# A change to a kernel

A Trainium2 kernel in Tile for eight cores. Each change is traced through the code before it is run; then its result is given, and at the end why.

## The inputs

From the reference program:

~~~python
kernel_name = 'mk_adaln_d1_jaxref_r4_ea7bb2'
~~~

The reference program's inputs, by name, type and shape, before any split over the cores:

~~~text
L0_attn_X: bfloat16 [2, 2048, 1024]
L0_attn_Wq: bfloat16 [1024, 1024]
L0_attn_Wk: bfloat16 [1024, 256]
L0_attn_Wv: bfloat16 [1024, 256]
L0_attn_Wo: bfloat16 [1024, 1024]
L0_ffn_W: bfloat16 [1024, 1024]
L0_ffn_b: bfloat16 [1024]
L0_ffn_A: bfloat16 [64, 1024]
L0_ffn_B: bfloat16 [1024, 64]
L0_ffn_gate_w: bfloat16 [4, 1024]
L0_ffn_gate_b: bfloat16 [4]
L0_c: bfloat16 [2, 1024]
L0_wmod: bfloat16 [1024, 6144]
~~~

## The kernel

This version passes the check below.

~~~python
import numpy as np
import ml_dtypes
from concourse import mybir
import concourse.bass as bass
from concourse.replica_groups import get_dma_mask_from_physical
from concourse.libnrt import logical_to_physical_core_id, CoreAddress
F32 = mybir.dt.float32
F16 = mybir.dt.float16
BF = mybir.dt.bfloat16
I32 = mybir.dt.int32
AF = mybir.ActivationFunctionType
ALU = mybir.AluOpType
AX = mybir.AxisListType
ET = mybir.EngineType
GROUP = [list(range(8))]
SCALE = float(1.0 / np.sqrt(np.float32(32.0)))
SHIFT = 60.0
NKM = 64
def wait(ns):
    return -ns
GAP = wait(1000)
UNIT = 64.0
DEN_OK = 1e30
BUDGET = {0: 800, 1: 650, 2: 650, 3: 650}
def input_shard_spec():
    return {}
def _tables():
    half = 16
    inv = 1.0 / (10000.0 ** (np.arange(half, dtype=np.float64) / half))
    pos = np.arange(2048, dtype=np.float64)
    ang = pos[:, None] * inv[None, :]
    cos, sin = np.cos(ang), np.sin(ang)
    kt = np.concatenate([cos, -sin, sin], axis=1).reshape(16, 128, 48).astype(np.float32)
    m = np.arange(128) % 16
    qc = cos[:, m].reshape(16, 128, 128).transpose(0, 2, 1)
    qs = sin[:, m].reshape(16, 128, 128).transpose(0, 2, 1)
    qt = np.stack([qc, qs], axis=2).astype(np.float16)
    return kt, qt
def _consts():
    ident = np.eye(128)
    rot = np.zeros((128, 128))
    for blk in range(4):
        for m in range(16):
            rot[blk * 32 + m + 16, blk * 32 + m] = -1.0
            rot[blk * 32 + m, blk * 32 + m + 16] = 1.0
    c16 = np.concatenate([ident, rot], axis=1).astype(np.float16)
    q = np.arange(128)[:, None]
    k = np.arange(128)[None, :]
    mask = np.where(k > q, -1e30, 0.0)
    kk, qq = np.arange(128)[:, None], np.arange(128)[None, :]
    tri = np.where(kk > qq, 0.0, 3e38)
    cbf = np.concatenate([ident, mask, tri], axis=1).astype(ml_dtypes.bfloat16)
    return c16, cbf
def kernel(tc, ins, outs):
    nc = tc.nc
    V, G, A, T = nc.vector, nc.gpsimd, nc.scalar, nc.tensor
    X = ins["L0_attn_X"]
    out = outs[0]
    kt_np, qt_np = _tables()
    c16_np, cbf_np = _consts()
    kt_d = nc.inline_tensor(kt_np, "ktab")
    qt_d = nc.inline_tensor(qt_np, "qtab")
    c16_d = nc.inline_tensor(c16_np, "c16")
    cbf_d = nc.inline_tensor(cbf_np, "cbf")
    CH = [(0, 0), (0, 1), (1, 0), (1, 1)]
    with tc.sbuf_pool(name="cst", bufs=1) as cp, tc.sbuf_pool(name="wrk", bufs=2) as wp, \
            tc.psum_pool(name="psS", bufs=2) as psS, tc.psum_pool(name="psO", bufs=1) as psO, \
            tc.psum_pool(name="psW", bufs=3) as psW, tc.manual_schedule():
        QC = 225
        def psw(shape, dt, name):
            return psW.tile(shape, dt, name=name, tag="W")
        pid = nc.sync.partition_id()
        c_raw = cp.tile([16, 128], BF, name="c_raw")
        A.dma_start(out=c_raw[:], in_=ins["L0_c"][:, :].rearrange("b (k f) -> (b k) f", f=128))
        c16 = cp.tile([128, 256], F16, name="c16t")
        A.dma_start(out=c16[:], in_=c16_d[:, :])
        xs = {i: cp.tile([128, 1024], BF, name=f"x{i}") for i in range(4)}
        def load_x(i):
            b, hf = CH[i]
            nc.sync.dma_start(out=xs[i][:], in_=X[b, bass.ds(hf * 1024 + pid * 128, 128), :])
        wm = cp.tile([128, 8, 6, 128], BF, name="wm")
        wmv = ins["L0_wmod"][:, :].rearrange("(k p) (s f) -> p k s f", p=128, s=6)
        def load_wm(s):
            nc.sync.dma_start(out=wm[:, :, s, :], in_=wmv[:, :, s, bass.ds(pid * 128, 128)])
        load_wm(0)
        load_wm(1)
        load_x(0)
        Wkv = cp.tile([128, 8, 512], BF, name="Wkv")
        nc.sync.dma_start(out=Wkv[:, :, 0:256], in_=ins["L0_attn_Wk"][:, :].rearrange("(k p) f -> p k f", p=128))
        Wq = cp.tile([128, 8, 1024], BF, name="Wq")
        ktab = {hf: cp.tile([128, 48], F32, name=f"ktab{hf}") for hf in range(2)}
        qtab = {hf: cp.tile([128, 2, 128], F16, name=f"qtab{hf}") for hf in range(2)}
        cbf = cp.tile([128, 384], BF, name="cbft")
        Wraw = cp.tile([128, 8, 1024], BF, name="Wraw")
        Wo = cp.tile([128, 8, 1024], BF, name="Wo")
        agr = cp.tile([68, 1024], BF, name="agr")
        Br = cp.tile([128, 8, 64], BF, name="Br")
        BT = cp.tile([65, 1024], BF, name="BT")
        gbrow = cp.tile([1, 68], BF, name="gbrow")
        def load_tab(hf):
            nc.sync.dma_start(out=ktab[hf][:], in_=kt_d[bass.ds(hf * 8 + pid, 1), :, :].rearrange("o p f -> (o p) f"))
            nc.sync.dma_start(out=qtab[hf][:], in_=qt_d[bass.ds(hf * 8 + pid, 1), :, :, :].rearrange("o p c t -> (o p) c t"))
        def load_first():
            G.memset(Wkv[0:1, 0:1, 256:257], 0.0)
            load_tab(0)
            nc.sync.dma_start(out=Wkv[:, :, 256:512], in_=ins["L0_attn_Wv"][:, :].rearrange("(k p) f -> p k f", p=128))
            wqv = ins["L0_attn_Wq"][:, :].rearrange("(k p) f -> p k f", p=128)
            G.memset(Wq[0:1, 0:1, 0:1], 0.0)
            for h in range(2):
                nc.sync.dma_start(out=Wq[:, :, h * 512:h * 512 + 512], in_=wqv[:, :, h * 512:h * 512 + 512])
            load_x(1)
            nc.sync.dma_start(out=cbf[:], in_=cbf_d[:, :])
            load_tab(1)
        wv_ = ins["L0_ffn_W"][:, :].rearrange("(k p) f -> p k f", p=128)
        def load_w():
            G.memset(Wraw[0:1, 0:4:2, 0:1], 0.0)
            for h in range(2):
                nc.sync.dma_start(out=Wraw[:, h * 2:h * 2 + 2, :], in_=wv_[:, h * 2:h * 2 + 2, :])
        def load_rest():
            def held(t):
                V.memset(t, 0.0)
            for i in (2, 3):
                held(xs[i][0:1, 0:1])
                load_x(i)
            for h in (2, 3):
                held(Wraw[0:1, h * 2, 0:1])
                nc.sync.dma_start(out=Wraw[:, h * 2:h * 2 + 2, :], in_=wv_[:, h * 2:h * 2 + 2, :])
            yield GAP
            fill.done.add("ldw")
            for s in (2, 3, 4, 5):
                held(wm[0:1, 0, s, 0:1])
                load_wm(s)
                yield GAP
            held(agr[0:1, 0:1])
            nc.sync.dma_start(out=agr[0:64, :], in_=ins["L0_ffn_A"][:, :])
            nc.sync.dma_start(out=agr[64:68, :], in_=ins["L0_ffn_gate_w"][:, :])
            nc.sync.dma_start(out=Br[:], in_=ins["L0_ffn_B"][:, :].rearrange("(k p) f -> p k f", p=128))
            nc.sync.dma_start(out=BT[64:65, :], in_=ins["L0_ffn_b"][:].unsqueeze(0))
            nc.sync.dma_start(out=gbrow[:, 64:68], in_=ins["L0_ffn_gate_b"][:].unsqueeze(0))
            yield GAP
            wo_ = ins["L0_attn_Wo"][:, :].rearrange("(k p) f -> p k f", p=128)
            for h in range(4):
                held(Wo[0:1, h * 2, 0:1])
                nc.sync.dma_start(out=Wo[:, h * 2:h * 2 + 2, :], in_=wo_[:, h * 2:h * 2 + 2, :])
                yield GAP
        id16 = c16[:, 0:128]
        rot16 = c16[:, 128:256]
        idbf = cbf[:, 0:128]
        mask128 = cbf[:, 128:256]
        maskbf = cbf[:, 128:128 + NKM]
        tri4 = cbf[:, 256:384].unsqueeze(1).to_broadcast([128, 4, 128])
        ones16 = cp.tile([128, 128], F16, name="ones16")
        V.memset(ones16[:], 1.0)
        V.memset(gbrow[:], 0.0)
        def warm(n):
            p = psw([128, 256], F32, "warm")
            for _ in range(2 * n):
                T.matmul(p[:], lhsT=ones16[:], rhs=c16[:], start=True, stop=True)
        QaB = [cp.tile([128, 2, 2, 512], F16, name=f"Qa{i}") for i in range(3)]
        KaB = [cp.tile([128, 2, 2048], F16, name=f"Ka{b}") for b in range(2)]
        send = cp.tile([128, 8, QC], F16, name="send")
        G.memset(send[:, :, 160:193], 0.0)
        G.memset(send[:, :, 160:161], UNIT)
        G.memset(send[:, :, 192:193], 1.0)
        def zero_q(i, p, eng):
            rows = slice(32 + 64 * p, 64 + 64 * p)
            zero(QaB[i][rows].rearrange("p u s t -> p (u s t)"), rows, eng)
        def zero_k(b, p, eng):
            rows = slice(64 - 64 * p, 128 - 64 * p)
            zero(KaB[b][rows, p, :], rows, eng)
        def zero(t, rows, eng):
            if eng is G:
                G.memset(t, 0.0)
            else:
                A.activation(t, ones16[rows, 0:1].to_broadcast([rows.stop - rows.start, 2048]), AF.Copy, scale=0.0)
        for p in range(2):
            zero_q(2, p, G)
        mhalf = cp.tile([128, 1], F32, name="mhalf")
        V.memset(mhalf[:], -0.5)
        fin = Wraw
        tmTs = cp.tile([65, 2, 128], F16, name="tmT")
        V.memset(tmTs[64:65, :, :], 1.0)
        def coll(dst, src, then=None, **kw):
            with tc.collective(replica_groups=GROUP, shared_outs=[dst], sems=1) as cc:
                (s,) = cc.sems
                n = cc.remote_dma_broadcast_einops(dst, src, remote_sem=s, **kw)
                if then:
                    then()
                cc.wait_inc(s, n, acquire=[dst])
        def half_stats(st, h, src):
            V.bn_stats(st[:, h, :], src)
        def ln_finish(st, src, nm, box):
            mv = wp.tile([128, 2], F32, name=f"mv{nm}", tag="mv")
            V.bn_aggr(mv[:], st[:])
            v = wp.tile([128, 1], F32, name=f"v{nm}", tag="v")
            V.tensor_scalar(v[:], mv[:, 1:2], 1e-5, None, op0=ALU.add)
            rstd = wp.tile([128, 1], F32, name=f"rstd{nm}", tag="rstd")
            G.tensor_tensor(rstd[:], v[:], mhalf[:], op=ALU.pow)
            yield wait(1500)
            xn = wp.tile([128, 1024], F16, name=f"xn{nm}", tag="xn")
            for h in range(2):
                hs = slice(h * 512, h * 512 + 512)
                V.tensor_scalar(xn[:, hs], src[:, hs], mv[:, 0:1], rstd[:], op0=ALU.subtract, op1=ALU.mult)
            box.append(xn)
        def normed(src, nm, box):
            st = wp.tile([128, 2, 6], F32, name=f"st{nm}", tag="st")
            for h in range(2):
                half_stats(st, h, src[:, h * 512:h * 512 + 512])
            yield from ln_finish(st, src, nm, box)
        def trans(xn, mod, sh_col, sc_col, nm, act=False):
            pT = psw([128, 8, 128], F16, f"pT{nm}")
            for k in range(8):
                T.transpose(pT[:, k, :], xn[:, k * 128:k * 128 + 128], id16)
            hT = wp.tile([128, 8, 128], F16, name=f"hT{nm}", tag="hT")
            for k in range(8):
                if k == 4:
                    yield 560
                    yield wait(900)
                if act and k % 2:
                    A.activation(hT[:, k, :], pT[:, k, :], AF.Identity, bias=mod[:, k, sh_col:sh_col + 1], scale=mod[:, k, sc_col:sc_col + 1])
                else:
                    V.tensor_scalar(hT[:, k, :], pT[:, k, :], mod[:, k, sc_col:sc_col + 1], mod[:, k, sh_col:sh_col + 1],
                                    op0=ALU.mult, op1=ALU.add)
            yield wait(1800)
            return hT
        e = cp.tile([16, 128], F32, name="e_c")
        A.activation(e[:], c_raw[:], AF.Exp, scale=-1.0)
        V.tensor_scalar(e[:], e[:], 1.0, None, op0=ALU.add)
        V.reciprocal(e[:], e[:])
        for p in range(2):
            zero_k(0, p, A)
            zero_q(0, p, A)
        for p in range(2):
            zero_q(1, p, A)
        sl = cp.tile([16, 128], F16, name="silu")
        V.tensor_tensor(sl[:], c_raw[:], e[:], op=ALU.mult)
        ps = psw([128, 16], F16, "ps_c")
        T.transpose(ps[:], sl[:], c16[0:16, 0:16])
        csT = cp.tile([128, 2, 8], F16, name="csT")
        V.tensor_copy(csT[:].rearrange("p b k -> p (b k)"), ps[:])
        def mod_mm(secs, name):
            p = psw([128, len(secs), 2], F32, name)
            for n, s in enumerate(secs):
                for k in range(8):
                    T.matmul(p[:, n, :], lhsT=wm[:, k, s, :], rhs=csT[:, :, k], start=(k == 0), stop=(k == 7))
            return p
        warm(3)
        pA = mod_mm((0, 1), "ps_modA")
        mA = cp.tile([128, 2, 2], F32, name="mA")
        V.tensor_copy(mA[:, 0, :], pA[:, 0, :])
        V.tensor_scalar(mA[:, 1, :], pA[:, 1, :], 1.0, None, op0=ALU.add)
        modA = cp.tile([128, 8, 4], F32, name="modA")
        def first_then():
            load_first()
        coll(modA[:], mA[:].rearrange("p s b -> p (s b)"), then=first_then, repeat="R p f -> S p R f")
        box0 = []
        for _ in normed(xs[0][:], "q0", box0):
            pass
        for p in range(2):
            zero_k(1, p, G)
        warm(11)
        modBt = cp.tile([128, 8, 8], F32, name="modB")
        def mod_b():
            pB = mod_mm((2, 3, 4, 5), "ps_modB")
            mB = cp.tile([128, 4, 2], F32, name="mB")
            V.tensor_copy(mB[:, 1, :], pB[:, 1, :])
            V.tensor_scalar(mB[:, 2, :], pB[:, 2, :], 1.0, None, op0=ALU.add)
            g = cp.tile([128, 2, 2], F32, name="g_raw")
            V.tensor_copy(g[:, 0, :], pB[:, 0, :])
            V.tensor_copy(g[:, 1, :], pB[:, 3, :])
            sg = cp.tile([128, 2, 2], F32, name="g_sg")
            V.tensor_scalar(sg[:], g[:], 0.0, 2.0, op0=ALU.is_ge, op1=ALU.mult)
            V.tensor_scalar(sg[:], sg[:], 1.0, None, op0=ALU.subtract)
            V.tensor_tensor(g[:], g[:], sg[:], op=ALU.mult)
            V.tensor_scalar(g[:], g[:], 0.25, None, op0=ALU.max)
            V.tensor_tensor(mB[:, 0, :], g[:, 0, :], sg[:, 0, :], op=ALU.mult)
            V.tensor_tensor(mB[:, 3, :], g[:, 1, :], sg[:, 1, :], op=ALU.mult)
            yield 800
            coll(modBt[:], mB[:].rearrange("p s b -> p (s b)"), repeat="R p f -> S p R f")
            yield GAP
        recv, Qa, Ka = {}, {}, {}
        def qkv(c, box=None):
            b, hf = CH[c]
            if box is None:
                box = []
                yield from normed(xs[c][:], f"q{c}", box)
                if c == 3:
                    Qa[c] = QaB[c % 3]
                    clear_max(c)
                yield wait(700)
            hT = yield from trans(box[0], modA, b, 2 + b, f"q{c}")
            if c == 0:
                warm(10)
            pk = psw([128, 512], F32, f"pkv{c}")
            for k in range(8):
                T.matmul(pk[:], lhsT=hT[:, k, :], rhs=Wkv[:, k, :], start=(k == 0), stop=(k == 7))
                if k % 2:
                    yield 526
            kk = wp.tile([128, 8, 32], F16, name=f"kk{c}", tag="kk", bufs=1)
            def copy(o, i):
                if c == 0:
                    A.activation(o, i, AF.Copy)
                else:
                    V.tensor_copy(o, i)
            copy(kk[:].rearrange("p h d -> p (h d)"), pk[:, 0:256])
            copy(send[:, :, 193:225], pk[:, 256:512].rearrange("p (h d) -> p h d", h=8))
            kr = wp.tile([128, 8, 32], F32, name=f"kr{c}", tag="kr", bufs=1)
            kr2 = wp.tile([128, 8, 32], F32, name=f"kr2{c}", tag="kr2", bufs=1)
            cosb = ktab[hf][:, 0:16].unsqueeze(1).to_broadcast([128, 8, 16])
            nsinb = ktab[hf][:, 16:32].unsqueeze(1).to_broadcast([128, 8, 16])
            sinb = ktab[hf][:, 32:48].unsqueeze(1).to_broadcast([128, 8, 16])
            V.tensor_tensor(kr[:, :, 0:16], kk[:, :, 0:16], cosb, op=ALU.mult)
            V.tensor_tensor(kr[:, :, 16:32], kk[:, :, 16:32], cosb, op=ALU.mult)
            V.tensor_tensor(kr2[:, :, 0:16], kk[:, :, 16:32], nsinb, op=ALU.mult)
            V.tensor_tensor(kr2[:, :, 16:32], kk[:, :, 0:16], sinb, op=ALU.mult)
            V.tensor_tensor(send[:, :, 128:160], kr[:], kr2[:], op=ALU.add)
            nj = 2 if c == 0 else 4
            cb_ = qtab[hf][:, 0, :].unsqueeze(1).to_broadcast([128, nj, 128])
            sb_ = qtab[hf][:, 1, :].unsqueeze(1).to_broadcast([128, nj, 128])
            qs = []
            def proj(g):
                pq = psw([128, nj, 128], F32, f"pq{c}{g}")
                for j in range(nj):
                    o = (g * nj + j) * 128
                    for k in range(8):
                        T.matmul(pq[:, j, :], lhsT=Wq[:, k, o:o + 128], rhs=hT[:, k, :], start=(k == 0), stop=(k == 7))
                    if j < nj - 1:
                        yield 540
                q16 = wp.tile([128, nj, 128], F16, name=f"q16{c}{g}", tag="q16")
                copy(q16[:], pq[:])
                qa = wp.tile([128, nj, 128], F16, name=f"qa{c}{g}", tag="qa")
                V.tensor_tensor(qa[:], q16[:], cb_, op=ALU.mult)
                qs.append((q16, qa))
                yield 540
            def rope(g):
                q16, qa = qs[g]
                pr = psw([128, nj, 128], F32, f"pr{c}{g}")
                T.matmul(pr[:].rearrange("p j t -> p (j t)"), lhsT=rot16, rhs=q16[:].rearrange("p j t -> p (j t)"), start=True, stop=True)
                qb = wp.tile([128, nj, 128], F16, name=f"qb{c}{g}", tag="qb", bufs=1)
                V.tensor_tensor(qb[:], pr[:], sb_, op=ALU.mult)
                V.tensor_tensor(send[:, g * nj:g * nj + nj, 0:128], qa[:], qb[:], op=ALU.add)
            yield from proj(0)
            for g in range(1, 8 // nj):
                it = proj(g)
                yield next(it)
                if nj == 4:
                    yield next(it)
                rope(g - 1)
                yield 263
                yield from it
            yield wait(1800)
            rope(8 // nj - 1)
            yield 263
            if c == 0:
                warm(10)
            recv[c] = cp.tile([128, 8, QC], F16, name=f"recv{c}")
            coll(recv[c][:], send[:], then=load_w if c == 0 else None, rearrange="R p S f -> S p R f")
        def unpack(c):
            b, hf = CH[c]
            r = recv[c]
            if hf == 0:
                Ka[b] = KaB[b]
            qa = Qa[c] = QaB[c % 3]
            base = hf * 1024
            def keys(q0, q1, on_act):
                pk = psw([128, q1 - q0, 128], F16, f"pka{c}{q0}")
                for q in range(q0, q1):
                    T.transpose(pk[0:64, q - q0, :], r[:, q, 128:192], id16)
                cols = slice(base + q0 * 128, base + q1 * 128)
                src = pk[0:64].rearrange("p q t -> p (q t)")
                if on_act:
                    A.activation(Ka[b][0:64, 0, cols], src, AF.Copy)
                else:
                    V.tensor_copy(Ka[b][0:64, 0, cols], src)
                return lambda: V.tensor_copy(Ka[b][64:128, 1, cols], Ka[b][0:64, 0, cols])
            if c == 0:
                keys(0, 1, False)()
                second = keys(1, 8, True)
                fill_queries(c, 0, 1)
                yield 600
                yield from row_max(c, 0)
                second()
                fill_queries(c, 1, 2)
                yield 1
                return
            second = keys(0, 8, False)
            fill_queries(c, 0, 2)
            yield 600
            second()
            yield wait(2500)
            yield from row_max(c, 0)
            yield from row_max(c, 1)
            yield wait(3000)
        def row_max(c, hb):
            b, hf = CH[c]
            qa = Qa[c]
            if True:
                mneg = wp.tile([128, 2, 2, 4], F32, name=f"mneg{c}{hb}", tag="mneg")
                for sl_ in range(2):
                    pm = psw([128, 4, 2, NKM], F32, f"pm{c}{hb}{sl_}")
                    for qq in range(4):
                        qb = hb * 4 + qq
                        masked = hf == 0 and qb * 128 < NKM
                        if masked:
                            T.matmul(pm[:, qq, :, :], lhsT=idbf, rhs=maskbf.unsqueeze(1).to_broadcast([128, 2, NKM]), start=True, stop=False)
                        T.matmul(pm[:, qq, :, :], lhsT=qa[:, hb, sl_, qq * 128:qq * 128 + 128], rhs=Ka[b][:, :, 0:NKM],
                                 start=not masked, stop=True)
                    V.tensor_reduce(mneg[:, :, sl_, :].rearrange("p a q -> p q a"), pm[:], axis=AX.X, op=ALU.max, negate=True)
                yield 600
                yield wait(2500)
                if c == 0 and hb == 0:
                    warm(5)
                put_max(c, hb, mneg)
                if c == 0 and hb == 0:
                    warm(12)
        def put_max(c, hb, mneg):
            m16 = wp.tile([128, 16], F16, name=f"m16{c}{hb}", tag="m16")
            V.tensor_scalar(m16[:], mneg[:].rearrange("p a b c -> p (a b c)"), 1.0 / UNIT, -SHIFT / SCALE / UNIT, op0=ALU.mult, op1=ALU.add)
            pt = psw([16, 128], F16, f"pmt{c}{hb}")
            T.transpose(pt[:], m16[:], id16)
            mt = wp.tile([16, 128], F16, name=f"mt{c}{hb}", tag="mt")
            V.tensor_copy(mt[:], pt[:])
            for p in range(2):
                nc.sync.dma_start(out=Qa[c][32 + 64 * p:33 + 64 * p, hb, :, :].rearrange("o s (q t) -> o (s q) t", t=128),
                                  in_=mt[8 * p:8 * p + 8, :])
        def fill_queries(c, u0, u1):
            for g in range(4):
                V.tensor_copy(Qa[c][64 * (g // 2):64 * (g // 2) + 32, u0:u1, g % 2, :].rearrange("p u (r t) -> p u r t", r=4),
                              recv[c][32 * g:32 * g + 32, u0 * 4:u1 * 4, 0:128].rearrange("p (u r) t -> p u r t", u=u1 - u0))
        def clear_max(c):
            for p in range(2):
                G.memset(Qa[c][32 + 64 * p:33 + 64 * p, :, :, :], 0.0)
        def true_max(c):
            b, hf = CH[c]
            for hb in range(2):
                mneg = wp.tile([128, 2, 2, 4], F32, name=f"tneg{c}{hb}", tag="mneg")
                for qq in range(4):
                    nk = (hf * 8 + hb * 4 + qq + 1) * 128
                    for p in range(2):
                        for sl_ in range(2):
                            for k0 in [*range(0, nk - 128, 512), nk - 128]:
                                w = 128 if k0 == nk - 128 else min(512, nk - 128 - k0)
                                pm = psw([128, 512], F32, f"tm{c}{hb}{qq}{p}{sl_}{k0}")
                                last = k0 + w == nk
                                T.matmul(pm[:, 0:w], lhsT=Qa[c][:, hb, sl_, qq * 128:qq * 128 + 128], rhs=Ka[b][:, p, k0:k0 + w],
                                         start=True, stop=not last)
                                if last:
                                    T.matmul(pm[:, 0:w], lhsT=idbf, rhs=mask128, start=False, stop=True)
                                m = mneg[:, p, sl_, qq:qq + 1]
                                if k0 == 0:
                                    V.tensor_reduce(m, pm[:, 0:w], axis=AX.X, op=ALU.max, negate=True)
                                else:
                                    t1 = wp.tile([128, 1], F32, name=f"t1{c}{hb}{qq}{p}{sl_}{k0}", tag="t1")
                                    V.tensor_reduce(t1[:], pm[:, 0:w], axis=AX.X, op=ALU.max, negate=True)
                                    V.tensor_tensor(m, m, t1[:], op=ALU.min)
                put_max(c, hb, mneg)
        WT = cp.tile([128, 8, 1024], BF, name="WT")
        AGT = cp.tile([128, 8, 68], BF, name="AGT")
        def prep_weights():
            for k in range(8):
                p = psw([128, 8, 128], BF, f"pw{k}")
                for o in range(8):
                    T.transpose(p[:, o, :], Wraw[:, o, k * 128:k * 128 + 128], idbf)
                A.activation(WT[:, k, :], p[:].rearrange("p o f -> p (o f)"), AF.Copy)
                yield 540
                yield GAP
        def prep_small():
            p = psw([128, 8, 68], BF, "pag")
            for k in range(8):
                T.transpose(p[:, k, :], agr[:, k * 128:k * 128 + 128], cbf[0:68, 0:68])
            V.tensor_copy(AGT[:], p[:])
            yield 300
            yield GAP
            p = psw([64, 1024], BF, "pbt")
            for k in range(8):
                T.transpose(p[:, k * 128:k * 128 + 128], Br[:, k, :], idbf)
            V.tensor_copy(BT[0:64, :], p[:])
            yield 540
            yield GAP
        gbc = {}
        wmf = wm[:].rearrange("p k s f -> p (k s f)").bitcast(F16)
        mod16 = cp.tile([128, 8, 8], F16, name="mod16")
        def gate_bc():
            V.tensor_copy(mod16[:], modBt[:])
            yield wait(500)
            for n, col in ((0, 0), (1, 6)):
                for b in range(2):
                    gt = gbc[n, b] = wmf[:, (n * 2 + b) * 1024:(n * 2 + b) * 1024 + 1024]
                    for h in range(2):
                        p = psw([128, 4, 128], F32, f"pg{n}{b}{h}")
                        for q in range(4):
                            T.matmul(p[:, q, :], lhsT=mod16[:, h * 4 + q, col + b:col + b + 1].to_broadcast([128, 128]), rhs=id16,
                                     start=True, stop=True)
                        V.tensor_copy(gt[:, h * 512:h * 512 + 512], p[:].rearrange("p q t -> p (q t)"))
                    yield 526
                    yield wait(1500)
        OTr = {}
        x1s = Wkv[:].rearrange("p k f -> p (k f)").bitcast(F32)
        def post(c, tail=False):
            b, hf = CH[c]
            ot = OTr[c]
            x1 = x1s[:, c % 2 * 1024:c % 2 * 1024 + 1024]
            st = wp.tile([128, 2, 6], F32, name=f"stp{c}", tag="st")
            for h in range(2):
                hs = slice(h * 512, h * 512 + 512)
                p = psw([128, 512], F32, f"px1{c}{h}")
                for j in range(8):
                    T.matmul(p[:], lhsT=ot[:, j, 0:128], rhs=Wo[:, j, hs], start=(j == 0), stop=(j == 7))
                    if j % 2:
                        yield 526
                V.tensor_tensor(x1[:, hs], p[:], gbc[0, b][:, hs], op=ALU.mult)
                V.tensor_tensor(x1[:, hs], x1[:, hs], xs[c][:, hs], op=ALU.add)
                half_stats(st, h, x1[:, hs])
            if tail:
                warm(12)
            yield wait(1500)
            box = []
            yield from ln_finish(st, x1, f"p{c}", box)
            yield wait(1000)
            hT = yield from trans(box[0], modBt, 2 + b, 4 + b, f"p{c}")
            fill.done.add(f"px{c}")
            tmT = tmTs[:, c % 2, :]
            ob = wp.tile([128, 1024], BF, name=f"ob{c}", tag="ob")
            obs[c] = ob
            pf = {}
            def ffn(h):
                pf[h] = psw([128, 512], F32, f"pf{c}{h}")
                for k in range(8):
                    T.matmul(pf[h][:], lhsT=hT[:, k, :], rhs=WT[:, k, h * 512:h * 512 + 512], start=(k == 0), stop=False)
                    if k % 2:
                        yield 526
            def ffn_end(h):
                hs = slice(h * 512, h * 512 + 512)
                T.matmul(pf[h][:], lhsT=tmT, rhs=BT[:, hs], start=False, stop=True)
                og = wp.tile([128, 512], F32, name=f"og{c}{h}", tag="og")
                V.tensor_tensor(og[:], pf[h][:], gbc[1, b][:, hs], op=ALU.mult)
                V.tensor_tensor(ob[:, hs], og[:], x1[:, hs], op=ALU.add)
            if tail:
                yield from ffn(0)
            tg = psw([128, 68], F32, f"tg{c}")
            T.matmul(tg[:], lhsT=ones16[0:1, :], rhs=gbrow[:], start=True, stop=False)
            for k in range(8):
                T.matmul(tg[:], lhsT=hT[:, k, :], rhs=AGT[:, k, :], start=False, stop=(k == 7))
            ts = wp.tile([128, 68], F32, name=f"ts{c}", tag="ts")
            V.tensor_copy(ts[:], tg[:])
            yield 320
            L = wp.tile([128, 3], F32, name=f"L{c}", tag="L")
            R_ = wp.tile([128, 3], F32, name=f"R{c}", tag="R")
            s = [ts[:, 64 + q:65 + q] for q in range(4)]
            V.tensor_copy(L[:, 0:1], s[0])
            V.tensor_copy(R_[:, 2:3], s[3])
            V.tensor_tensor(L[:, 1:2], s[0], s[1], op=ALU.max)
            V.tensor_tensor(R_[:, 1:2], s[2], s[3], op=ALU.max)
            V.tensor_tensor(L[:, 2:3], L[:, 1:2], s[2], op=ALU.max)
            V.tensor_tensor(R_[:, 0:1], R_[:, 1:2], s[1], op=ALU.max)
            V.tensor_tensor(L[:], L[:], R_[:], op=ALU.is_lt)
            tm = wp.tile([128, 64], F16, name=f"tm{c}", tag="tm")
            V.tensor_copy(tm[:, 0:8], ts[:, 0:8])
            for n, (a0, a1) in enumerate(((8, 16), (16, 32), (32, 64))):
                V.tensor_scalar(tm[:, a0:a1], ts[:, a0:a1], L[:, n:n + 1], None, op0=ALU.mult)
            yield from ffn(1 if tail else 0)
            pt = psw([64, 128], F16, f"ptm{c}")
            T.transpose(pt[:], tm[:], id16)
            V.tensor_copy(tmT[0:64, :], pt[:])
            yield 60
            if not tail:
                yield wait(1000)
            if tail:
                deliver_halves(c, ffn_end)
                return
            ffn_end(0)
            yield 263
            yield from ffn(1)
            ffn_end(1)
            yield 263
        obs = {}
        def to_rank0(dst, src):
            with tc.collective(replica_groups=GROUP, shared_outs=[fin[:]], sems=1, alternate_barrier_sems=True) as cc:
                (sm,) = cc.sems
                for arm in tc.SwitchCoreId([ET.Pool], n=128):
                    rank = arm.logical % 8
                    tgt = arm.logical - rank
                    def phys(l):
                        return logical_to_physical_core_id(l, arm.node_id_4)
                    ta = CoreAddress.from_physical(phys(tgt))
                    if rank:
                        mask = get_dma_mask_from_physical(int(arm) % 128, phys(tgt))
                        cc.remote_dma(dst(rank), src, remote_sem=sm, pid=ta.pnc, routing_id=ta.rid, dma_engine_mask=mask)
                    else:
                        cc.wait_entry_barrier(synchronizes=[fin[:]])
                        tot = 0
                        for q in range(1, 8):
                            tot += bin(get_dma_mask_from_physical(phys(tgt + q), phys(tgt))).count("1")
                        cc.wait_inc(sm, tot, acquire=[fin[:]])
        finh = [fin[:].rearrange("p r f -> p (r f)")[:, h * 4096:h * 4096 + 4096].rearrange("p (r f) -> p r f", r=8) for h in range(2)]
        def deliver_halves(c, make):
            b, hf = CH[c]
            base = hf * 1024
            with tc.collective(replica_groups=GROUP, shared_outs=[fin[:]], sems=2, alternate_barrier_sems=True) as cc:
                sm = cc.sems
                for h in range(2):
                    hs = slice(h * 512, h * 512 + 512)
                    make(h)
                    nc.sync.dma_start(out=out[b, base:base + 128, hs], in_=obs[c][:, hs])
                    for arm in tc.SwitchCoreId([ET.Pool], n=128):
                        rank = arm.logical % 8
                        tgt = arm.logical - rank
                        def phys(l):
                            return logical_to_physical_core_id(l, arm.node_id_4)
                        ta = CoreAddress.from_physical(phys(tgt))
                        if rank:
                            mask = get_dma_mask_from_physical(int(arm) % 128, phys(tgt))
                            cc.remote_dma(finh[h][:, rank, :], obs[c][:, hs], remote_sem=sm[h], pid=ta.pnc, routing_id=ta.rid,
                                          dma_engine_mask=mask)
                        else:
                            if h == 0:
                                cc.wait_entry_barrier(synchronizes=[fin[:]])
                            tot = 0
                            for q in range(1, 8):
                                tot += bin(get_dma_mask_from_physical(phys(tgt + q), phys(tgt))).count("1")
                            cc.wait_inc(sm[h], tot, acquire=[finh[h]])
                    nc.sync.dma_start(out=out[b, base + 128:base + 1024, hs].rearrange("(r p) f -> p r f", p=128), in_=finh[h][:, 1:8, :])
        def deliver(c):
            b, hf = CH[c]
            base = hf * 1024
            to_rank0(lambda rank: fin[:, rank, :], obs[c][:])
            nc.sync.dma_start(out=out[b, base:base + 128, :], in_=obs[c][:])
            nc.sync.dma_start(out=out[b, base + 128:base + 1024, :].rearrange("(r p) f -> p r f", p=128), in_=fin[:, 1:8, :])
            yield GAP
        class Fill:
            def __init__(self):
                self.live = []
                self.done = set()
                self.now = 0.0
                self.ready = {}
            def add(self, name, *gens):
                def chain():
                    for g in gens:
                        yield from g()
                self.live.append((name, chain()))
                self.ready[name] = self.now
            def step(self, budget):
                used = 0
                while used < budget:
                    for name, it in list(self.live):
                        if self.ready[name] > self.now:
                            continue
                        try:
                            got = next(it)
                        except StopIteration:
                            self.live.remove((name, it))
                            self.done.add(name); print("DONE", name, getattr(self,"n",None), int(self.now))
                            break
                        if got < 0:
                            self.ready[name] = self.now - got
                            continue
                        used += got
                        self.now += got
                        break
                    else:
                        break
                return used
            def drain(self, name):
                while name not in self.done:
                    if not self.step(400):
                        self.now += 200
        fill = Fill()
        ORDER = [0, 1, 2, 3]
        blocks = []
        for c in ORDER:
            b, hf = CH[c]
            for il in range(4):
                i = hf * 4 + il
                for kb in range(2 * i + 2):
                    blocks.append((c, il, kb, 2 * i + 2))
        Ss, OTs = {}, {}
        dmax = cp.tile([128, 2, 4, 1], F32, name="dmax")
        V.memset(dmax[:], 0.0)
        Ocur = [None]
        safe = [False]
        def emit_S(n, paired):
            c, il, kb, nkb = blocks[n]
            b, hf = CH[c]
            if il == 0 and kb == 0:
                fill.drain(f"un{c}")
            if c == 0 and il == 2 and kb == 0:
                fill.drain("in0b")
            lo = 128 if kb == nkb - 1 else 0
            S = psS.tile([128, 4, 256], F32, name=f"S{n}", tag="S")
            for p in range(2):
                rows = slice(64 * p, 64 * p + 64) if paired else slice(0, 128)
                T.matmul(S[:, 2 * p:2 * p + 2, lo:256], lhsT=Ka[b][rows, p, kb * 128:kb * 128 + 128],
                         rhs=Qa[c][rows, il // 2, :, (il % 2) * 256 + lo:(il % 2) * 256 + 256], start=True, stop=True)
            P = wp.tile([128, 4, 256], BF, name=f"P{n}", tag="P", bufs=5)
            A.activation(P[:, :, lo:256], S[:, :, lo:256], AF.Exp, scale=SCALE)
            if kb >= nkb - 2:
                V.tensor_tensor(P[:, :, lo:lo + 128], P[:, :, lo:lo + 128], tri4, op=ALU.min)
            Ss[n] = P
        def emit_PV(n):
            c, il, kb, nkb = blocks[n]
            b, hf = CH[c]
            P = Ss.pop(n)
            if kb == 0:
                Ocur[0] = psO.tile([128, 2, 4, 33], F32, name=f"O{n}", tag="O")
                if il == 0:
                    OTs[c] = wp.tile([128, 8, 129], F16, name=f"OT{c}{safe[0]}", tag="OT")
            O = Ocur[0]
            v = recv[b * 2 + kb // 8][:, kb % 8, 192:225]
            last = kb == nkb - 1
            for u in range(1 if last else 0, 2):
                for h in range(4):
                    T.matmul(O[:, u, h, :], lhsT=P[:, h, u * 128:u * 128 + 128], rhs=v,
                             start=(kb == 0 and u == 0 and h == 0), stop=(kb == nkb - 1 - (1 - u)), skip_group_check=True)
            if last:
                osb = wp.tile([128, 2, 4, 33], F32, name=f"osb{n}", tag="osb", bufs=1)
                V.tensor_copy(osb[:], O[:])
                if not safe[0]:
                    V.tensor_tensor(dmax[:], dmax[:], osb[:, :, :, 0:1], op=ALU.max)
                rc = wp.tile([128, 2, 4, 1], F32, name=f"rc{n}", tag="rc")
                V.reciprocal(rc[:], osb[:, :, :, 0:1])
                on = wp.tile([128, 2, 4, 32], F16, name=f"on{n}", tag="on")
                V.tensor_tensor(on[:], osb[:, :, :, 1:33], rc[:].to_broadcast([128, 2, 4, 32]), op=ALU.mult)
                return lambda: finish_q(c, il, on)
        def finish_q(c, il, on):
            pt = psw([128, 2, 128], F16, f"pon{c}{il}")
            for u in range(2):
                T.transpose(pt[:, u, :], on[:, u, :, :].rearrange("p h d -> p (h d)"), id16)
            V.tensor_copy(OTs[c][:, 2 * il:2 * il + 2, 0:128], pt[:])
            if il == 3:
                OTr[c] = wp.tile([128, 8, 129], F16, name=f"OTr{c}{safe[0]}", tag="OTr")
                if c == 3:
                    dm = wp.tile([128, 1], F32, name=f"dm{safe[0]}", tag="t1")
                    V.tensor_reduce(dm[:], dmax[:].rearrange("p a b c -> p (a b c)"), axis=AX.X, op=ALU.max)
                    V.tensor_scalar(OTs[c][:, :, 128], dm[:].to_broadcast([128, 8]), DEN_OK, None, op0=ALU.is_ge)
                else:
                    V.memset(OTs[c][:, :, 128:129], 0.0)
                coll(OTr[c][:], OTs[c][:], rearrange="R p S f -> S p R f")
        def need(*names):
            def g():
                while not all(n in fill.done for n in names):
                    yield wait(500)
            return g
        def send_O(c):
            def g():
                while c not in OTr:
                    yield wait(500)
                yield wait(5000)
            return g
        fill.add("in0", lambda: qkv(0, box0))
        fill.drain("in0")
        box1 = []
        pre1 = normed(xs[1][:], "q1", box1)
        next(pre1)
        un0 = unpack(0)
        next(un0)
        for _ in pre1:
            pass
        fill.add("un0", lambda: un0)
        fill.drain("un0")
        fill.add("in0b", lambda: row_max(0, 1))
        def pause(ns):
            return lambda: iter([wait(ns)])
        fill.add("q1", lambda: qkv(1, box1))
        fill.add("un1", need("q1"), pause(5000), lambda: unpack(1))
        fill.add("un2", need("q2"), pause(5000), lambda: unpack(2))
        fill.add("un3", need("q3"), pause(5000), lambda: unpack(3))
        fill.add("ld", need("in0b"), pause(2500), load_rest)
        fill.add("q2", need("q1"), lambda: qkv(2))
        fill.add("q3", need("q2"), lambda: qkv(3))
        fill.add("wt", need("ldw"), pause(4000), prep_weights)
        fill.add("gate", need("ld"), pause(6000), mod_b, prep_small, gate_bc)
        fill.add("post0", need("q3", "gate", "wt"), send_O(0), lambda: post(0))
        fill.add("out0", need("post0"), lambda: deliver(0))
        fill.add("post1", need("px0"), send_O(1), lambda: post(1))
        fill.add("out1", need("out0", "post1"), lambda: deliver(1))
        fill.add("post2", need("post0", "out0", "px1"), send_O(2), lambda: post(2))
        fill.add("out2", need("out1", "post2"), lambda: deliver(2))
        emit_S(0, False)
        deferred = []
        carry = 0.0
        paired = False
        recent = []
        todo = []
        hold = 0
        for n in range(len(blocks) + 2):
            start = fill.now; fill.n = (n, blocks[n] if n < len(blocks) else None)
            if n + 1 < len(blocks):
                emit_S(n + 1, paired)
            if n < len(blocks):
                carry = min(carry + BUDGET[blocks[n][0]], 900)
                got = fill.step(carry)
                carry -= got
                recent = (recent + [got])[-3:]
                paired = sum(recent) >= 600
            ready, deferred = [d for d in deferred if d[0] <= n], [d for d in deferred if d[0] > n]
            for _, d in ready:
                d()
            if hold:
                hold -= 1
            else:
                while todo:
                    m = todo.pop(0)
                    d = emit_PV(m)
                    if d:
                        deferred.append((n + 3, d))
                        hold = 1
                        break
            if n < len(blocks):
                todo.append(n)
            fill.now = max(start + 950, fill.now + 680)
        while todo:
            d = emit_PV(todo.pop(0))
            if d:
                deferred.append((0, d))
        for _, d in deferred:
            d()
        fill.drain("out2")
        warm(16)
        fill.add("post3", lambda: post(3, True))
        fill.drain("post3")
        fl = wp.tile([128, 1], F16, name="fl", tag="fl", bufs=1)
        V.tensor_reduce(fl[:], OTr[3][:, :, 128], axis=AX.X, op=ALU.max)
        pfl = psw([1, 1], F32, "pfl")
        T.matmul(pfl[:], lhsT=fl[:], rhs=ones16[:, 0:1], start=True, stop=True)
        fli = cp.tile([1, 1], I32, name="fli")
        V.tensor_copy(fli[:], pfl[:])
        unsafe = nc.values_load(fli[0:1, 0:1], min_val=0, max_val=128)
        safe[0] = True
        with tc.If(unsafe > 0):
            for c in ORDER:
                Qa[c] = QaB[c % 3]
                clear_max(c)
                fill_queries(c, 0, 2)
                true_max(c)
                for n in [n for n in range(len(blocks)) if blocks[n][0] == c]:
                    emit_S(n, False)
                    d = emit_PV(n)
                    if d:
                        d()
                for _ in post(c):
                    pass
                for _ in deliver(c):
                    pass
~~~

## The check

Each version is built for the chip and then run in the instruction-level simulator with its race detector on. The run must end, and the outputs must be finite and agree with the reference within bounds. A version can fail by a data race, a semaphore race, a deadlock, NaN or inf, wrong values, a read of memory that it has not written, or a refusal by the build. The simulator fills memory that was never written with NaN and refuses most reads of bytes that still belong to an earlier tile. Tile gives a tile its slot at its first write; tiles of one tag take their slots in the order in which the code first writes them, while other ready work may be reordered; a deadlock over slots is found when the kernel is built.

## Change 1, to the kernel above

~~~diff
--- before.py
+++ after.py
@@ -106,9 +106,9 @@
             nc.sync.dma_start(out=Wkv[:, :, 256:512], in_=ins["L0_attn_Wv"][:, :].rearrange("(k p) f -> p k f", p=128))
             wqv = ins["L0_attn_Wq"][:, :].rearrange("(k p) f -> p k f", p=128)
             G.memset(Wq[0:1, 0:1, 0:1], 0.0)
+            load_x(1)
             for h in range(2):
                 nc.sync.dma_start(out=Wq[:, :, h * 512:h * 512 + 512], in_=wqv[:, :, h * 512:h * 512 + 512])
-            load_x(1)
             nc.sync.dma_start(out=cbf[:], in_=cbf_d[:, :])
             load_tab(1)
         wv_ = ins["L0_ffn_W"][:, :].rearrange("(k p) f -> p k f", p=128)
@@ -122,6 +122,7 @@
             for i in (2, 3):
                 held(xs[i][0:1, 0:1])
                 load_x(i)
+            fill.done.add("ldx")
             for h in (2, 3):
                 held(Wraw[0:1, h * 2, 0:1])
                 nc.sync.dma_start(out=Wraw[:, h * 2:h * 2 + 2, :], in_=wv_[:, h * 2:h * 2 + 2, :])
@@ -279,7 +280,7 @@
             coll(modBt[:], mB[:].rearrange("p s b -> p (s b)"), repeat="R p f -> S p R f")
             yield GAP
         recv, Qa, Ka = {}, {}, {}
-        def qkv(c, box=None):
+        def qkv(c, box=None, side=None):
             b, hf = CH[c]
             if box is None:
                 box = []
@@ -296,24 +297,29 @@
                 T.matmul(pk[:], lhsT=hT[:, k, :], rhs=Wkv[:, k, :], start=(k == 0), stop=(k == 7))
                 if k % 2:
                     yield 526
-            kk = wp.tile([128, 8, 32], F16, name=f"kk{c}", tag="kk", bufs=1)
+            if side:
+                next(side)
             def copy(o, i):
                 if c == 0:
                     A.activation(o, i, AF.Copy)
                 else:
                     V.tensor_copy(o, i)
-            copy(kk[:].rearrange("p h d -> p (h d)"), pk[:, 0:256])
-            copy(send[:, :, 193:225], pk[:, 256:512].rearrange("p (h d) -> p h d", h=8))
-            kr = wp.tile([128, 8, 32], F32, name=f"kr{c}", tag="kr", bufs=1)
-            kr2 = wp.tile([128, 8, 32], F32, name=f"kr2{c}", tag="kr2", bufs=1)
-            cosb = ktab[hf][:, 0:16].unsqueeze(1).to_broadcast([128, 8, 16])
-            nsinb = ktab[hf][:, 16:32].unsqueeze(1).to_broadcast([128, 8, 16])
-            sinb = ktab[hf][:, 32:48].unsqueeze(1).to_broadcast([128, 8, 16])
-            V.tensor_tensor(kr[:, :, 0:16], kk[:, :, 0:16], cosb, op=ALU.mult)
-            V.tensor_tensor(kr[:, :, 16:32], kk[:, :, 16:32], cosb, op=ALU.mult)
-            V.tensor_tensor(kr2[:, :, 0:16], kk[:, :, 16:32], nsinb, op=ALU.mult)
-            V.tensor_tensor(kr2[:, :, 16:32], kk[:, :, 0:16], sinb, op=ALU.mult)
-            V.tensor_tensor(send[:, :, 128:160], kr[:], kr2[:], op=ALU.add)
+            def keys():
+                kk = wp.tile([128, 8, 32], F16, name=f"kk{c}", tag="kk", bufs=1)
+                copy(kk[:].rearrange("p h d -> p (h d)"), pk[:, 0:256])
+                copy(send[:, :, 193:225], pk[:, 256:512].rearrange("p (h d) -> p h d", h=8))
+                kr = wp.tile([128, 8, 32], F32, name=f"kr{c}", tag="kr", bufs=1)
+                kr2 = wp.tile([128, 8, 32], F32, name=f"kr2{c}", tag="kr2", bufs=1)
+                cosb = ktab[hf][:, 0:16].unsqueeze(1).to_broadcast([128, 8, 16])
+                nsinb = ktab[hf][:, 16:32].unsqueeze(1).to_broadcast([128, 8, 16])
+                sinb = ktab[hf][:, 32:48].unsqueeze(1).to_broadcast([128, 8, 16])
+                V.tensor_tensor(kr[:, :, 0:16], kk[:, :, 0:16], cosb, op=ALU.mult)
+                V.tensor_tensor(kr[:, :, 16:32], kk[:, :, 16:32], cosb, op=ALU.mult)
+                V.tensor_tensor(kr2[:, :, 0:16], kk[:, :, 16:32], nsinb, op=ALU.mult)
+                V.tensor_tensor(kr2[:, :, 16:32], kk[:, :, 0:16], sinb, op=ALU.mult)
+                V.tensor_tensor(send[:, :, 128:160], kr[:], kr2[:], op=ALU.add)
+            if c != 1:
+                keys()
             nj = 2 if c == 0 else 4
             cb_ = qtab[hf][:, 0, :].unsqueeze(1).to_broadcast([128, nj, 128])
             sb_ = qtab[hf][:, 1, :].unsqueeze(1).to_broadcast([128, nj, 128])
@@ -339,8 +345,16 @@
                 qb = wp.tile([128, nj, 128], F16, name=f"qb{c}{g}", tag="qb", bufs=1)
                 V.tensor_tensor(qb[:], pr[:], sb_, op=ALU.mult)
                 V.tensor_tensor(send[:, g * nj:g * nj + nj, 0:128], qa[:], qb[:], op=ALU.add)
-            yield from proj(0)
+            it = proj(0)
+            if c == 1:
+                for _ in range(3):
+                    yield next(it)
+                keys()
+            yield from it
             for g in range(1, 8 // nj):
+                if side and g == 2:
+                    for _ in side:
+                        pass
                 it = proj(g)
                 yield next(it)
                 if nj == 4:
@@ -351,8 +365,6 @@
             yield wait(1800)
             rope(8 // nj - 1)
             yield 263
-            if c == 0:
-                warm(10)
             recv[c] = cp.tile([128, 8, QC], F16, name=f"recv{c}")
             coll(recv[c][:], send[:], then=load_w if c == 0 else None, rearrange="R p S f -> S p R f")
         def unpack(c):
@@ -408,11 +420,7 @@
                     V.tensor_reduce(mneg[:, :, sl_, :].rearrange("p a q -> p q a"), pm[:], axis=AX.X, op=ALU.max, negate=True)
                 yield 600
                 yield wait(2500)
-                if c == 0 and hb == 0:
-                    warm(5)
                 put_max(c, hb, mneg)
-                if c == 0 and hb == 0:
-                    warm(12)
         def put_max(c, hb, mneg):
             m16 = wp.tile([128, 16], F16, name=f"m16{c}{hb}", tag="m16")
             V.tensor_scalar(m16[:], mneg[:].rearrange("p a b c -> p (a b c)"), 1.0 / UNIT, -SHIFT / SCALE / UNIT, op0=ALU.mult, op1=ALU.add)
@@ -746,26 +754,30 @@
                     yield wait(500)
                 yield wait(5000)
             return g
-        fill.add("in0", lambda: qkv(0, box0))
-        fill.drain("in0")
+        def take(g, ns):
+            while ns > 0:
+                ns -= max(next(g), 0)
         box1 = []
-        pre1 = normed(xs[1][:], "q1", box1)
-        next(pre1)
+        for _ in qkv(0, box0, normed(xs[1][:], "q1", box1)):
+            pass
+        q1 = qkv(1, box1)
+        take(q1, 560 + 4 * 526)
         un0 = unpack(0)
-        next(un0)
-        for _ in pre1:
+        take(un0, 1200)
+        take(q1, 3 * 540)
+        for _ in un0:
             pass
-        fill.add("un0", lambda: un0)
-        fill.drain("un0")
+        take(q1, 5 * 540)
+        fill.done.add("un0")
         fill.add("in0b", lambda: row_max(0, 1))
         def pause(ns):
             return lambda: iter([wait(ns)])
-        fill.add("q1", lambda: qkv(1, box1))
+        fill.add("q1", lambda: q1)
         fill.add("un1", need("q1"), pause(5000), lambda: unpack(1))
         fill.add("un2", need("q2"), pause(5000), lambda: unpack(2))
         fill.add("un3", need("q3"), pause(5000), lambda: unpack(3))
         fill.add("ld", need("in0b"), pause(2500), load_rest)
-        fill.add("q2", need("q1"), lambda: qkv(2))
+        fill.add("q2", need("q1", "ldx"), pause(3000), lambda: qkv(2))
         fill.add("q3", need("q2"), lambda: qkv(3))
         fill.add("wt", need("ldw"), pause(4000), prep_weights)
         fill.add("gate", need("ld"), pause(6000), mod_b, prep_small, gate_bc)
~~~

### Trace

1. The diff, hunk by hunk.
- `load_first`: `load_x(1)` moves ahead of the two `Wq` loads on the sync queue; tile `x1`.
- `load_rest`: adds `fill.done.add("ldx")` after `load_x(2)` and `load_x(3)`.
- `qkv`: new argument `side`. `next(side)` runs after the `pk` matmuls. The K/V copies and K rope go into a closure `keys()`, called at once unless `c == 1`. Touches tags kk, kr, kr2, W and `send`.
- `proj(0)`: for `c == 1`, three steps, then `keys()`, then the rest. `side` is finished at `g == 2`.
- Three `warm` calls are removed (tag W, never read).
- The driver: `qkv(0, box0, normed(...))` runs straight through. Then `q1` and `un0` are hand-interleaved by `take`; "un0" is marked done; `q1` is added to Fill part-way.
- "q2" now needs "q1" and "ldx" plus a pause.

2. The moved load. `load_x(1)` writes `xs[1]`, a bufs=1 tile with no earlier writer. Its first reader is `half_stats(st, h, src[...])` in `normed(xs[1][:], "q1", box1)`, first advanced inside `qkv(0)`. `load_first` was traced before that, through `coll(modA[:], ..., then=first_then, ...)`. The writer precedes the reader, and Tile makes the semaphore.

3. `side` in `qkv(0)`. The first `next(side)` writes `st`, `mv`, `v` and `rstd` for q1 and stops at `yield wait(1500)`. Each of these tags has 2 buffers in `wp`, and q0 used one. Here `nj = 2`, so `g` runs 1, 2, 3, and at `g == 2` the loop `for _ in side` writes xnq1 and appends it to `box1`. Tag xn then holds xnq0 and xnq1, two of two. xnq0's readers were the transposes in `trans`, already traced. Box1 is filled before `qkv(1, box1)` starts, so `box[0]` exists. The Pool `pow` for q1 is now traced ahead of the recv[0] collective, so it waits on nothing new.

4. `take(q1, 560 + 4 * 526)`, by hand. `qkv(1)` skips the normalisation because `box` is a list. `trans` yields 560, -900, -1800; negatives count as 0. The `pk` loop yields 526 at k = 1, 3, 5, 7. The budget 2664 reaches zero exactly at the fourth 526. pkv1 is complete in PSUM and unread; its reader `keys()` comes later.

5. `take(un0, 1200)`. `unpack(0)` allocates pka00 and pka01, runs `fill_queries(c, 0, 1)`, yields 600, then `row_max(0, 0)` allocates two `pm` tiles and yields 600. Budget is 0, stop. Question: does tag W (3 slots) deadlock with pkv1 held? Allocations after pkv1 are pka00, pka01, pm0, pm1, and each has its readers (copy or reduce) traced before or beside it, none needing pkv1's release. Two slots circulate if a freed slot can be taken out of rotation. If slots went strictly round robin, pm0 would need pkv1's slot while pkv1's only reader is traced later: a cycle. The printed `post(3, True)` decides this: `pf30`, `tg3`, `pf31`, `ptm3` are four W tiles in order, and `pf30` is read only in `deliver_halves` after `ptm3` is used. Round robin would lock there in the passing version, so freed slots are taken from a pool. Two slots suffice here.

6. `take(q1, 3 * 540)`. The `c != 1` guard skips `keys()`. `proj(0)` allocates pq10 and yields 540 after j = 0, 1, 2; stop. Live W tiles: pkv1 and pq10, two of three. The rest of `un0` skips the -2500 wait and calls `put_max`, whose `pt` takes the third slot and is freed by `V.tensor_copy(mt[:], pt[:])`. Then `second()` and `fill_queries(c, 1, 2)` use no PSUM beyond pka01, whose ScalarE copy is already done. The peak is three, and no tile waits for a later-traced release.

7. `take(q1, 5 * 540)`. `keys()` runs first and reads pkv1, which frees it. Then j = 3 fills pq10, `copy(q16...)` follows, 540. For `g = 1`: two `next` steps give 540 + 540, `rope(0)` allocates pr10 beside pq11, 263, then 540, then the closing 540 after its copy. Sum 2963 against 2700, so the stop falls at the end of `proj(1)`. Left for Fill: `wait(1800)`, `rope(1)`, the collective on `recv[1]`. `fill.add("q1", lambda: q1)` does `yield from` on the same generator and resumes there.
Does the split of pq10 disturb accumulation? The PSUM page of the Trainium skill says a `first_mm` matmul clears bits over its own 2 KiB bank only. Between j = 2 and j = 3 the interleaved matmuls write other tiles, hence other banks, and j = 0..2 were already closed groups.

8. The shared `send` buffer. Could q1 overwrite it while recv[0]'s broadcast still reads it? The writers for c = 1 are `copy(send[:, :, 193:225], ...)` and the `V.tensor_tensor` into 128:160, both on VectorE, and later `rope`. All are traced after the whole of `un0`, whose VectorE copies read `recv[0]` and sit behind `acquire=[dst]`. Before the change the same VectorE order held: un0 first, then q1's writes. What precedes un0 now, `trans` and the `pk` matmuls, does not touch `send`. How Tile covers the broadcast's read of its source is not printed, but this order is unchanged. Delaying `keys()` keeps that order.

9. Other single-buffer tags. kk, kr, kr2 (bufs=1) of c = 1 follow c = 0's readers in trace order. q16 and qa (2 slots): for c = 0, q16 of `g` needs `g-2`, whose `rope` was traced earlier. hTq0 and hTq1 fill two slots, and hTq2 waits on q0's projections, long traced. `mod`, `qtab[1]`, `ktab[1]` come from `load_tab(1)`, in `load_first`. No operand changes engine or memory kind.

10. The removed warm calls write W tiles that nothing reads.

11. Names in Fill. "in0" vanishes; the only `need` names left are in0b, q1, q2, q3, ldw, ldx, ld, gate, wt, px, post and out names. `emit_S(0, False)` drains "un0", now added by hand, and needs `Ka[0]` and `Qa[0]`, which `unpack(0)` set. Cycle check: q2 needs ldx, set in "ld", which needs "in0b", which needs nothing. So `drain("un2")` ends, with `now += 200` passing the pauses. The new need also puts the trace of xs[2]'s load ahead of its read by `normed`.

12. Collective order. Delaying q2 may shift recv[2] against modBt in the issue sequence, but each uses its own destination and the trace is the same on all cores. `out0` still follows `post0`, which needs q3, gate and wt, so the reuse of `Wkv`, `wm` and `Wraw` stays behind their last readers.

13. Weighing. No step left a fault. The riskiest new access is pkv1 held in PSUM across the whole of `un0`; it closes because `un0` needs at most the third slot in `put_max`, freed by `V.tensor_copy(mt[:], pt[:])`, and `keys()` then reads pkv1. The remaining doubt is a slot cycle or an unseen collective ordering rule. A pass is forecast.

Verdict before the run: it passes the check (chance of passing: 85 in 100).

### Result

The version passed the check.

## Why change 1 passed

A near version read memory that it had not written, or went out of bounds:

~~~text
concourse.bass_interp.WorkerFailure: Worker process crashed during simulation: 1 (exit code 1), 2 (exit code 1), 3 (exit code 1), 4 (exit code 1), 5 (exit code 1), 6 (exit code 1), 7 (exit code 1), 8 (exit code 1)
Worker 1 raised RuntimeError: Attempt to read data for sbuf tensor x2_119 (id: 10) accessed memory that's uninitialized
(The other workers' errors are in this exception's `raised`, and on stderr.)
~~~

From that version to this one:

~~~diff
--- before.py
+++ after.py
@@ -123,4 +123,5 @@
                 held(xs[i][0:1, 0:1])
                 load_x(i)
+            fill.done.add("ldx")
             for h in (2, 3):
                 held(Wraw[0:1, h * 2, 0:1])
@@ -777,5 +778,5 @@
         fill.add("un3", need("q3"), pause(5000), lambda: unpack(3))
         fill.add("ld", need("in0b"), pause(2500), load_rest)
-        fill.add("q2", need("q1"), lambda: qkv(2))
+        fill.add("q2", need("q1", "ldx"), pause(3000), lambda: qkv(2))
         fill.add("q3", need("q2"), lambda: qkv(3))
         fill.add("wt", need("ldw"), pause(4000), prep_weights)
~~~

The code decides it: the read of `xs[2]` must be traced after its load. Tile orders accesses by trace order, so a read traced before its load waits for nothing.

`xs[2]` is loaded in `load_rest`, under "ld". That starts after "in0b", which yields 600 and `wait(2500)`, and after `pause(2500)`. `normed(xs[c][:], ...)` in `qkv(2)` reads it. The change runs most of `q1` by hand before Fill gets it; only `wait(1800)`, `rope(1)`, `yield 263` and the collective remain.

With only `need("q1")`, "q2" starts about 3,400 ns into Fill's clock (in0b's 600 and the driver's own clock steps included), before a load due at some 5,900. The near version's message, `x2_119` "uninitialized", names that tile; the reader is likely `bn_stats` in `normed`.

Here `fill.done.add("ldx")` stands after both `load_x(i)` calls, and `need("q1", "ldx")` holds the trace of `qkv(2)` behind it. `pause(3000)` only spaces the work.

In the kernel before the change no name protected this. The whole of `q1` was Fill work (560 + 2104 + 4320 + 526 = 7,510 ns, plus waits), so the load was traced first through duration alone.

The trace in hindsight. Step 11 decided it: "The new need also puts the trace of xs[2]'s load ahead of its read by `normed`." It treated this as one check among others, and step 13 named pkv1 in PSUM as riskiest; the near version's run points to `xs[2]`.

One clause of step 9 is false: `mod` does not come from `load_tab(1)`; it is `modA`, filled by `coll(modA[:], ...)`, also traced before `qkv(1)`, so nothing turns on it. Step 12's reason is loose for `wm`: its reuse by `gate_bc` is ordered by `mod_b` coming first in "gate", not by `out0` following `post0`. The sums 2664, 1620 and 2963 recount correctly.

Step 8 rests on how Tile covers the broadcast's read of `send`, which is not printed. Step 5's slot-pool rule is an inference from `post(3, True)`. The pass settles both doubts for the simulator on this version; behaviour on a chip is not run.

To carry over. When a change runs part of a generator outside a budgeted scheduler, check each later job whose loads were traced first only because that generator took long. Such a job needs an explicit name for the load in its `need` or in the `need` of a job that it waits for, or the load traced earlier.
